# Two-layer residual recurrent network: LSTM followed by tanh RNN

A Trainium2 kernel in raw Bass, and a series of changes to it. Each change is traced through the code, then its result is given.

The kernel runs 512 steps of an LSTM layer whose output is added to its input, and a tanh RNN layer that trails it by four steps and adds its own state. The tensor engine fills PSUM with input products in spans of four steps, plain for the first chunk of 16 steps and through seven half-size products with precomputed sums afterwards, and adds recurrent products of fp16 high and low parts of weights and state. The scalar engine doubles weights, writes biases and seeds into PSUM and evaluates the tanh functions; the vector engine transposes, forms the cell and states, and writes the low parts. The gpsimd engine forms sums of `x_sb` in `x_sums`, and the sync engine loads double-buffered chunks and stores groups of eight steps. The engines are ordered by explicit semaphores, among them `slot_done`, which counts input-product slots, one ahead of the step loop and at most one per step.

## The inputs

The reference program's inputs, by name, type and shape:

~~~text
x: float32 [16, 512, 512]
cond_1024: float32 [16, 512]
L0_cond_Wx: float32 [512, 2048]
L0_cond_Wh: float32 [512, 2048]
L0_cond_b: float32 [2048]
L1_cond_Wx: float32 [512, 512]
L1_cond_Wh: float32 [512, 512]
L1_cond_b: float32 [512]
~~~

## The kernel

This version passes the check below.

~~~python
from contextlib import ExitStack
import numpy as np
import concourse.bass as bass
from concourse import mybir
BATCH, STEPS, DIM = 16, 512, 512
P = 128
SUB = DIM // P
QUADS, QUAD = 4, 32
GATES = 4
HALVES = 2
SUBH = SUB // HALVES
BLOCKS = GATES * SUB
BLOCKSH = BLOCKS // HALVES
COLS, COLSH = BLOCKS * QUAD, BLOCKSH * QUAD
COLS1 = SUB * QUAD
CHUNK = 16
CHUNKS = STEPS // CHUNK
GROUP = 8
GROUPS = STEPS // GROUP
PAIR = 2
PAIRS = STEPS // PAIR
SPAN = 2 * PAIR
SPANS, PER_CHUNK = STEPS // SPAN, CHUNK // SPAN
UNITS_OF_PART = (0, 4, 7, 11, 14)
SLOTS = SPAN * SPANS - 5
STEPS_OF_X_SUMS = (3, 4, 7, 8)
PLAIN = PER_CHUNK
WX0_SUMS_FROM = 5
HIGH_BEHIND = ((0,), (1, 2), (3,), (4,))
Y0_PAIRS = 4
LAG = 4
H_SCALE = 2.0 ** 15
CELL = SUB * BATCH
CELLH = CELL // HALVES
fp32, fp16, i32 = mybir.dt.float32, mybir.dt.float16, mybir.dt.int32
ALU = mybir.AluOpType
ACT = mybir.ActivationFunctionType
def residual_lstm_rnn(nc, xT, h0T, wx0, wh0, b0, wx1, wh1, b1, yT):
    with ExitStack() as ctx:
        def sb(name, shape, dt=fp32):
            return ctx.enter_context(nc.sbuf_tensor(name, shape, dt))
        def pb(name):
            return ctx.enter_context(nc.psum_tensor(name, [P, 512], fp32))
        def sem(name):
            return ctx.enter_context(nc.semaphore(name))
        wx0_sb = sb("wx0_sb", [P, SUB, QUADS, COLS])
        wh0_sb = sb("wh0_sb", [P, SUB, QUADS, COLS])
        wx1_sb = sb("wx1_sb", [P, SUB, QUADS, COLS1])
        wh1_sb = sb("wh1_sb", [P, SUB, QUADS, COLS1])
        wh0_part = [sb(f"wh0_part{i}", [P, SUB, QUADS, COLS], fp16) for i in range(2)]
        wh1_parts = sb("wh1_parts", [P, SUB, QUADS, SUB, 2, QUAD], fp16)
        wx0_sums = sb("wx0_sums", [P, 4, SUBH, QUADS, COLSH])
        b0_sb, b1_sb = sb("b0_sb", [P, COLS]), sb("b1_sb", [P, COLS1])
        b0_diff = sb("b0_diff", [P, COLSH])
        zeros = sb("zeros", [P, 512], fp16)
        ones, identity, diagonal = sb("ones", [P, P]), sb("identity", [P, P]), sb("diagonal", [P, P])
        column = sb("column", [P, P], i32)
        largest_slice, largest_slice1 = sb("largest_slice", [P, SUB]), sb("largest_slice1", [P, SUB])
        largest = [sb(f"largest{l}", [P, 1]) for l in range(2)]
        largest_all = [sb(f"largest_all{l}", [P, 1]) for l in range(2)]
        power = [sb(f"power{l}", [P, 1]) for l in range(2)]
        w_scale = [sb(f"w_scale{l}", [P, 1]) for l in range(2)]
        unscale = [sb(f"unscale{l}", [P, 1]) for l in range(2)]
        partition = sb("partition", [P, 1], i32)
        odd = sb("odd", [P, 1], i32)
        mask, mask_half = sb("mask", [P, PAIR]), sb("mask_half", [P, PAIR])
        mask_scaled = [sb(f"mask_scaled{l}", [P, PAIR]) for l in range(2)]
        h_first = sb("h_first", [P, SUB, 2 * BATCH])
        h0_parts = sb("h0_parts", [P, SUB, 2 * BATCH], fp16)
        h1_parts = sb("h1_parts", [P, SUB, 2 * BATCH], fp16)
        x_sb = sb("x_sb", [P, 2, SUB, CHUNK, BATCH])
        x_sums = sb("x_sums", [P, 2, 4, SUBH, PER_CHUNK, PAIR * BATCH])
        v_sb = sb("v_sb", [P, COLSH])
        c22_sb = [sb(f"c22_sb{i}", [P, COLSH]) for i in range(2)]
        y0 = sb("y0", [P, Y0_PAIRS, SUB, PAIR, BATCH])
        y1 = sb("y1", [P, 2, SUB, GROUP, BATCH])
        turned0 = sb("turned0", [P, HALVES, BLOCKSH, 2 * BATCH])
        gates_cell = sb("gates_cell", [P, HALVES, GATES + 1, CELLH])
        uv = sb("uv", [P, HALVES, 2, CELLH])
        o_scaled = sb("o_scaled", [P, HALVES, CELLH])
        h0_full = sb("h0_full", [P, CELL])
        pre0_sb, tanh_c_sb = sb("pre0_sb", [P, BLOCKSH * BATCH]), sb("tanh_c_sb", [P, CELLH])
        turned1, half1 = sb("turned1", [P, SUB, 4, BATCH]), sb("half1", [P, SUB, 2, BATCH])
        pre1 = sb("pre1", [P, CELL])
        h1_full = sb("h1_full", [P, CELL])
        rec0_first_ps, rec0_second_ps = [pb(f"rec0_first_ps{parity}") for parity in range(2)], pb("rec0_second_ps")
        in0_ps, c1_ps = [pb(f"in0_ps{i}") for i in range(2)], pb("c1_ps")
        rnn_ps, gate_ps = pb("rnn_ps"), pb("gate_ps")
        rec1_ps = rnn_ps[:, 0:2 * COLS1]
        rec1_by_part = rec1_ps.rearrange("p (b w c) -> p b w c", w=2, c=QUAD)
        in1_ps = [rnn_ps[:, (i + 2) * COLS1:(i + 3) * COLS1] for i in range(2)]
        pre0 = [gate_ps[:, 0:BLOCKSH * BATCH], pre0_sb[:, :]]
        z_ps, v_ps = ([in0_ps[i][:, lo:lo + COLSH] for i in range(2)] for lo in (0, COLSH))
        transposed_ps = gate_ps[:, 2 * P:3 * P]
        c11_ps, c12_ps = c1_ps[:, 0:COLSH], c1_ps[:, COLSH:COLS]
        tanh_c = [gate_ps[:, BLOCKSH * BATCH:BLOCKSH * BATCH + CELLH], tanh_c_sb[:, :]]
        wx0_in = [sem(f"wx0_in{k}") for k in range(SUB)]
        wh0_in = [sem(f"wh0_in{k}") for k in range(SUB)]
        wh1_in, wx1_in, b0_in, b1_in, h_in = (sem(n) for n in ("wh1_in", "wx1_in", "b0_in", "b1_in", "h_in"))
        x_first_in, x_in = sem("x_first_in"), [sem(f"x_in{i}") for i in range(2)]
        y1_out = [sem(f"y1_out{i}") for i in range(2)]
        zeroed, h_zeroed, cell_zeroed, numbered = sem("zeroed"), sem("h_zeroed"), sem("cell_zeroed"), sem("numbered")
        banks_begun, b0_doubled, wh0_doubled, wx0_doubled = (
            sem("banks_begun"), sem("b0_doubled"), sem("wh0_doubled"), sem("wx0_doubled"))
        prep, diagonal_done, transposed, masked, scaled = (
            sem("prep"), sem("diagonal_done"), sem("transposed"), sem("masked"), sem("scaled"))
        ones_done, identity_done = sem("ones_done"), sem("identity_done")
        w_high, w_low = sem("w_high"), sem("w_low")
        def sem_by_half(name):
            return [sem(f"{name}_{half}") for half in range(HALVES)]
        wx0_summed, x_summed, b0_diff_done = sem("wx0_summed"), sem("x_summed"), sem("b0_diff_done")
        first_biased, first_done = sem("first_biased"), sem("first_done")
        slot_done, z_biased, v_biased, c11_begun = sem("slot_done"), sem("z_biased"), sem("v_biased"), sem("c11_begun")
        v_copied, c12_begun, c22_done = sem("v_copied"), sem("c12_begun"), sem("c22_done")
        seed0_done = sem_by_half("seed0_done")
        rec0_done, turned0_done, pre0_done = (sem_by_half(n) for n in ("rec0_done", "turned0_done", "pre0_done"))
        gates_done, uv_done, cell_done = (sem_by_half(n) for n in ("gates_done", "uv_done", "cell_done"))
        o_scaled_done, tanh_c_done = sem_by_half("o_scaled_done"), sem_by_half("tanh_c_done")
        h0_full_done, h0_ready = sem_by_half("h0_full_done"), sem_by_half("h0_ready")
        y0_done = sem("y0_done")
        in1_biased, in1_done, seed1_done = sem("in1_biased"), sem("in1_done"), sem("seed1_done")
        rec1_done, turned1_done, pre1_done = sem("rec1_done"), sem("turned1_done"), sem("pre1_done")
        half1_done = sem("half1_done")
        h1_full_done, h1_high, h1_ready, y1_done = (
            sem("h1_full_done"), sem("h1_high"), sem("h1_ready"), sem("y1_done"))
        def rec0_ps(t, half):
            return (rec0_second_ps if half else rec0_first_ps[t % 2])[:, 0:COLSH]
        def slots_until(t):
            return min(t, SLOTS - 1) + 2
        def loads(v):
            return 16 * (v // 2 + 1)
        def g_columns(tile):
            return tile.rearrange("p q (h c) -> p (q h) c", h=HALVES)[:, :, COLSH - SUBH * QUAD:COLSH]
        END = STEPS + LAG + 1
        block = ctx.enter_context(nc.Block())
        @block.sync
        def _(sp):
            sp.dma_start(b0_sb[:, :], b0).then_inc(b0_in, 16)
            for k in range(SUB):
                sp.dma_start(wh0_sb[:, k], wh0[:, k]).then_inc(wh0_in[k], 16)
            sp.dma_start(x_sb[:, 0, :, 0:CHUNK // 2], xT[0, :, :, 0:CHUNK // 2]).then_inc(x_first_in, 16)
            sp.wait_ge(h_zeroed, 1)
            sp.dma_start(h_first[:, :, 0:BATCH], h0T).then_inc(h_in, 16)
            for k in range(SUB):
                sp.dma_start(wx0_sb[:, k], wx0[:, k]).then_inc(wx0_in[k], 16)
            sp.dma_start(b1_sb[:, :], b1).then_inc(b1_in, 16)
            sp.dma_start(x_sb[:, 0, :, CHUNK // 2:CHUNK], xT[0, :, :, CHUNK // 2:CHUNK]).then_inc(x_in[0], 16)
            sp.dma_start(wh1_sb[:, :], wh1).then_inc(wh1_in, 16)
            sp.dma_start(wx1_sb[:, :], wx1).then_inc(wx1_in, 16)
            sp.dma_start(x_sb[:, 1], xT[1]).then_inc(x_in[1], 16)
            for t in range(LAG + 1, END):
                v = t // CHUNK
                if t % CHUNK == 0 and v + 1 < CHUNKS:
                    sp.wait_ge(y0_done, t)
                    sp.wait_ge(slot_done, slots_until(t - 6))
                    sp.dma_start(x_sb[:, (v + 1) % 2], xT[v + 1]).then_inc(x_in[(v + 1) % 2], 16)
                s = t - LAG - 1
                if s % GROUP == GROUP - 1:
                    slot = s // GROUP % 2
                    sp.wait_ge(y1_done, s + 1)
                    sp.dma_start(yT[s // GROUP], y1[:, slot]).then_inc(y1_out[slot], 16)
            for slot in range(2):
                sp.wait_ge(y1_out[slot], 16 * GROUPS // 2)
        @block.gpsimd
        def _(pool):
            nc.gpsimd.memset(zeros[:, :], 0.0).then_inc(zeroed, 1)
            nc.gpsimd.memset(h_first[:, :, :], 0.0).then_inc(h_zeroed, 1)
            nc.gpsimd.memset(gates_cell[:, :, GATES], 0.0).then_inc(cell_zeroed, 1)
            nc.gpsimd.memset(ones[:, :], 1.0).then_inc(ones_done, 1)
            nc.gpsimd.iota(partition[:, :], [[0, 1]], 0, 1).then_inc(numbered, 1)
            nc.gpsimd.iota(column[:, :], [[1, P]], 0, -1).then_inc(numbered, 1)
            def sum_x(v, i):
                x = x_sb[:, v % 2].rearrange("p k (g r t) n -> p r k g (t n)", g=PER_CHUNK, r=2)
                a11, a12, a21, a22 = x[:, 0, 0:SUBH], x[:, 0, SUBH:SUB], x[:, 1, 0:SUBH], x[:, 1, SUBH:SUB]
                sums = x_sums[:, v % 2]
                if i == 0:
                    pool.wait_ge(x_in[v % 2], loads(v))
                    if v >= 3:
                        pool.wait_ge(slot_done, slots_until((v - 1) * CHUNK - 6))
                if i in (1, 3):
                    pool.wait_ge(x_summed, 4 * (v - 1) + i)
                out, one, op, other = ((sums[:, 0], a21, ALU.add, a22), (sums[:, 1], sums[:, 0], ALU.subtract, a11),
                                       (sums[:, 2], a11, ALU.subtract, a21), (sums[:, 3], a12, ALU.subtract, sums[:, 1]))[i]
                nc.gpsimd.tensor_tensor(out, one, other, op).then_inc(x_summed, 1)
            pool.wait_ge(b0_doubled, 1)
            nc.gpsimd.tensor_tensor(b0_diff[:, :], b0_sb[:, COLSH:COLS], b0_sb[:, 0:COLSH], ALU.subtract).then_inc(b0_diff_done, 1)
            for t in range(STEPS):
                v, c = divmod(t, CHUNK)
                if c in STEPS_OF_X_SUMS and v + 1 < CHUNKS:
                    pool.wait_ge(h0_ready[1], t)
                    sum_x(v + 1, STEPS_OF_X_SUMS.index(c))
        @block.tensor
        def _(pe):
            def tiles(out, states, weights):
                for q in range(QUADS):
                    last = nc.tensor.matmul(out[QUAD * q:QUAD * (q + 1)], states, weights(q), start=False, stop=True,
                                            tile_position=(0, QUAD * q), skip_group_check=True)
                return last
            def begin_banks():
                pe.wait_ge(zeroed, 1)
                for bank in (*in0_ps, c1_ps, rnn_ps, *rec0_first_ps, rec0_second_ps):
                    for q in range(QUADS):
                        last = nc.tensor.matmul(bank[QUAD * q:QUAD * (q + 1), :], zeros[:, 0:2 * BATCH], zeros[:, :],
                                                start=True, stop=True, tile_position=(0, QUAD * q))
                last.then_inc(banks_begun, 1)
            def x_pair(g, second, k):
                v, c = divmod(SPAN * g, CHUNK)
                c += PAIR if second else 0
                return x_sb[:, v % 2, k, c:c + PAIR].rearrange("p t n -> p (t n)")
            def x_sum(g, i, k):
                return x_sums[:, g // PER_CHUNK % 2, i, k, g % PER_CHUNK]
            def wx0_block(k_half, half):
                return lambda k, q: wx0_sb[:, k_half * SUBH + k, q, half * COLSH:(half + 1) * COLSH]
            def wx0_sum(i):
                return lambda k, q: wx0_sums[:, i, k, q]
            def sums_ready(g, i):
                pe.wait_ge(x_summed, 4 * (g // PER_CHUNK - 1) + i + 1)
                if g == PLAIN:
                    pe.wait_ge(wx0_summed, SUBH * (i + 1))
            def plain(out, g, second, half, k):
                return tiles(out, x_pair(g, second, k), lambda q: wx0_sb[:, k, q, half * COLSH:(half + 1) * COLSH])
            def first_span():
                pe.wait_ge(x_first_in, 16)
                pe.wait_ge(first_biased, 1)
                for k in range(SUB):
                    pe.wait_ge(wx0_doubled, k + 1)
                    plain(c11_ps, 0, 0, 0, k)
                    last = plain(c12_ps, 0, 0, 1, k)
                    if k == SUB - 1:
                        last.then_inc(first_done, 1)
                    plain(z_ps[0], 0, 1, 0, k)
                    plain(v_ps[0], 0, 1, 1, k)
                    last = plain(z_ps[1], 1, 1, 0, k)
                last.then_inc(slot_done, 1)
            def plain_part(g, part):
                out, second, half = ((z_ps[g % 2], 1, 0), (v_ps[g % 2], 1, 1), (c11_ps, 0, 0), (c12_ps, 0, 1))[part]
                if g == 2 and part == 0:
                    pe.wait_ge(x_in[0], 16)
                for k in range(SUB):
                    last = plain(out, g, second, half, k)
                last.then_inc(slot_done, 1)
            def transpose_largest(l):
                if l == 0:
                    pe.wait_ge(ones_done, 1)
                pe.wait_ge(diagonal_done, l + 1)
                nc.tensor.matmul(transposed_ps, ones[:, :], diagonal[:, :], start=True, stop=True).then_inc(transposed, 1)
            def units(g, first, end):
                z = z_ps[g % 2]
                products = (
                    (z, lambda k: x_pair(g, 0, k), wx0_block(0, 0)),
                    (v_ps[g % 2], lambda k: x_sum(g, 0, k), wx0_sum(0)),
                    (z, lambda k: x_sum(g, 1, k), wx0_sum(1)),
                    (c11_ps, lambda k: x_pair(g, 0, SUBH + k), wx0_block(1, 0)),
                    (z, lambda k: x_sum(g, 2, k), wx0_sum(2)),
                    (c12_ps, lambda k: x_sum(g, 3, k), wx0_block(1, 1)),
                    (z, lambda k: x_pair(g, 1, SUBH + k), wx0_sum(3)),
                )
                sum_of = {1: 0, 2: 1, 4: 2, 5: 3}
                for u in range(first, end):
                    j, k = divmod(u, 2)
                    if k == 0:
                        if j == 0 and g % PER_CHUNK == 0:
                            pe.wait_ge(x_in[g // PER_CHUNK % 2], loads(g // PER_CHUNK))
                        if j in sum_of:
                            sums_ready(g, sum_of[j])
                    out, states, weights = products[j]
                    last = tiles(out, states(k), lambda q: weights(k, q))
                last.then_inc(slot_done, 1)
            def first_recurrent0():
                for half in range(HALVES):
                    pe.wait_ge(seed0_done[half], 1)
                    for k in range(SUB):
                        last = tiles(rec0_ps(0, half), h_first[:, k],
                                     lambda q: wh0_sb[:, k, q, half * COLSH:(half + 1) * COLSH])
                    last.then_inc(rec0_done[half], 1)
            def recurrent0(t):
                for half in range(HALVES):
                    pe.wait_ge(seed0_done[half], t + 1)
                    cols = slice(half * COLSH, (half + 1) * COLSH)
                    for k in range(SUB):
                        if half == 0 and k % SUBH == 0:
                            pe.wait_ge(h0_ready[k // SUBH], t)
                        for part in range(2):
                            last = tiles(rec0_ps(t, half), h0_parts[:, k], lambda q: wh0_part[part][:, k, q, cols])
                    last.then_inc(rec0_done[half], 1)
            def input1(r, half):
                pe.wait_ge(in1_biased, r + 1)
                pe.wait_ge(y0_done, PAIR * (r + 1))
                for k in (range(SUB - 1, SUB) if half else range(SUB - 1)):
                    last = tiles(in1_ps[r % 2], y0[:, r % Y0_PAIRS, k].rearrange("p t n -> p (t n)"), lambda q: wx1_sb[:, k, q])
                if half == HALVES - 1:
                    last.then_inc(in1_done, 1)
            def recurrent1(s):
                if s:
                    pe.wait_ge(h1_ready, s)
                for k in range(SUB):
                    if s:
                        last = tiles(rec1_ps, h1_parts[:, k], lambda q: wh1_parts[:, k, q].rearrange("p b w c -> p (b w c)"))
                    else:
                        last = tiles(rec1_by_part[:, :, 0], h_first[:, k], lambda q: wh1_sb[:, k, q])
                last.then_inc(rec1_done, 1)
            begin_banks()
            transpose_largest(0)
            first_span()
            for t in range(STEPS + LAG):
                if t == 0:
                    pe.wait_ge(h_in, 16)
                    pe.wait_ge(wh0_doubled, SUB)
                    first_recurrent0()
                    pe.wait_ge(seed0_done[0], 2)
                    pe.wait_ge(c11_begun, 1)
                    plain_part(1, 1)
                elif t < STEPS:
                    if t == 1:
                        pe.wait_ge(w_low, 1)
                    if t == 3:
                        pe.wait_ge(h0_ready[0], t)
                        transpose_largest(1)
                    recurrent0(t)
                    if t < SLOTS:
                        g, part = divmod(t + 5, SPAN)
                        pe.wait_ge(seed0_done[0], t + 2)
                        if part == 0:
                            pe.wait_ge(z_biased, g - 1)
                        elif part == 1:
                            pe.wait_ge(c11_begun, g)
                        elif part == 2:
                            pe.wait_ge(c12_begun, g)
                        else:
                            pe.wait_ge(c22_done, g)
                            if g + 1 < SPANS:
                                pe.wait_ge(v_biased, g)
                        if g < PLAIN:
                            plain_part(g, part)
                        else:
                            units(g, UNITS_OF_PART[part], UNITS_OF_PART[part + 1])
                s = t - LAG
                if s >= 0:
                    pe.wait_ge(seed1_done, s + 1)
                    if s % 2 and s // 2 + 2 < PAIRS:
                        pe.wait_ge(in1_biased, s // 2 + 3)
                if 2 <= t < STEPS:
                    if t == 2:
                        pe.wait_ge(wx1_in, 16)
                    r, half = divmod(t - 2, PAIR)
                    input1(r, half)
                elif t == STEPS:
                    for half in range(HALVES):
                        input1(PAIRS - 1, half)
                if s == 0:
                    pe.wait_ge(wh1_in, 16)
                    recurrent1(0)
                elif s > 0:
                    if s == 1:
                        pe.wait_ge(w_low, 3)
                    recurrent1(s)
        @block.vector
        def _(dve):
            def abs_max(out, in_):
                return nc.vector.tensor_reduce(out, in_, mybir.AxisListType.X, ALU.max, apply_absolute_value=True)
            def flat(tile):
                return tile.rearrange("p q c -> p (q c)")
            def largest_of_slice(k):
                dve.wait_ge(wh0_doubled, k + 1)
                return abs_max(largest_slice[:, k:k + 1], flat(wh0_sb[:, k]))
            def make_diagonal(l):
                nc.vector.tensor_scalar(diagonal[:, :], identity[:, :], largest[l][:, :], 2.0 ** -90, ALU.mult,
                                        ALU.max).then_inc(diagonal_done, 1)
            for k in range(SUB - 1):
                largest_of_slice(k)
            dve.wait_ge(numbered, 2)
            nc.vector.tensor_scalar(odd[:, :], partition[:, :], 4, 1, ALU.logical_shift_right,
                                    ALU.bitwise_and).then_inc(prep, 1)
            nc.vector.tensor_scalar(identity[:, :], column[:, :], 0, None, ALU.is_equal).then_inc(identity_done, 1)
            dve.wait_ge(prep, 1)
            nc.vector.tensor_copy(mask[:, 1:2], odd[:, :]).then_inc(prep, 1)
            dve.wait_ge(prep, 2)
            nc.vector.tensor_scalar(mask[:, 0:1], mask[:, 1:2], -1.0, 1.0, ALU.mult, ALU.add).then_inc(masked, 1)
            largest_of_slice(SUB - 1).then_inc(prep, 1)
            dve.wait_ge(prep, 3)
            abs_max(largest[0][:, :], largest_slice[:, :]).then_inc(prep, 1)
            dve.wait_ge(prep, 4)
            dve.wait_ge(identity_done, 1)
            make_diagonal(0)
            def find_scale(l, done):
                dve.wait_ge(transposed, l + 1)
                abs_max(largest_all[l][:, :], transposed_ps).then_inc(prep, 1)
                dve.wait_ge(prep, done + 1)
                nc.vector.tensor_scalar(power[l][:, :].bitcast(i32), largest_all[l][:, :].bitcast(i32), 0x7F800000, None,
                                        ALU.bitwise_and).then_inc(prep, 1)
                dve.wait_ge(prep, done + 2)
                nc.vector.tensor_scalar(w_scale[l][:, :].bitcast(i32), power[l][:, :].bitcast(i32), -1.0,
                                        float((2 * 127 + 14) << 23), ALU.mult, ALU.add).then_inc(prep, 1)
                dve.wait_ge(prep, done + 3)
                dve.wait_ge(masked, 1)
                nc.vector.tensor_scalar(mask_scaled[l][:, :], mask[:, :], w_scale[l][:, :], H_SCALE / (l + 1), ALU.mult, ALU.mult)
                if l == 1:
                    nc.vector.tensor_scalar(mask_half[:, :], mask[:, :], 0.5, None, ALU.mult)
                nc.vector.tensor_scalar(unscale[l][:, :], power[l][:, :], (0.5 if l == 0 else 1.0) * 2.0 ** -14 / H_SCALE, None,
                                        ALU.mult).then_inc(scaled, 1)
                dve.wait_ge(scaled, l + 1)
                return done + 3
            def low_part(w32, l, high, low, high_done):
                dve.wait_ge(w_high, high_done)
                return nc.vector.scalar_tensor_tensor(low, w32, w_scale[l][:, :], high, ALU.mult, ALU.subtract)
            done = find_scale(0, 4)
            for j in range(2 * SUB):
                w32, high, low = (flat(w[:, j // 2, 2 * (j % 2):2 * (j % 2) + 2]) for w in (wh0_sb, *wh0_part))
                last = low_part(w32, 0, high, low, j + 1)
            last.then_inc(w_low, 1)
            def rnn_largest(half):
                if half == 0:
                    dve.wait_ge(wh1_in, 16)
                for k in range(SUBH * half, SUBH * (half + 1)):
                    last = abs_max(largest_slice1[:, k:k + 1], flat(wh1_sb[:, k]))
                if half:
                    last.then_inc(prep, 1)
                    dve.wait_ge(prep, done + 1)
                    abs_max(largest[1][:, :], largest_slice1[:, :]).then_inc(prep, 1)
                    dve.wait_ge(prep, done + 2)
                    make_diagonal(1)
            def rnn_low_parts(half):
                for k in range(SUBH * half, SUBH * (half + 1)):
                    w32 = wh1_sb[:, k].rearrange("p q (b c) -> p (q b) c", c=QUAD)
                    high, low = (wh1_parts[:, k, :, :, w].rearrange("p q b c -> p (q b) c") for w in range(2))
                    last = low_part(w32, 1, high, low, 2 * SUB + k + 1)
                last.then_inc(w_low, 1)
            def sum_wx0(i, k):
                b11, b12 = wx0_sb[:, k, :, 0:COLSH], wx0_sb[:, k, :, COLSH:COLS]
                b21, b22 = wx0_sb[:, SUBH + k, :, 0:COLSH], wx0_sb[:, SUBH + k, :, COLSH:COLS]
                if i == 0:
                    dve.wait_ge(wx0_doubled, SUB)
                if i in (1, 3):
                    dve.wait_ge(wx0_summed, SUBH * (i - 1) + k + 1)
                one, other = ((b12, b11), (b22, wx0_sums[:, 0, k]), (b22, b12), (b21, wx0_sums[:, 1, k]))[i]
                nc.vector.tensor_tensor(wx0_sums[:, i, k], one, other, ALU.subtract).then_inc(wx0_summed, 1)
            def slices(ap):
                return ap.rearrange("p (s n) -> p s n", n=BATCH)
            def turn0(half, t):
                dve.wait_ge(rec0_done[half], t + 1)
                nc.vector.transpose(turned0[:, half].rearrange("p b n -> p (b n)"),
                                    rec0_ps(t, half)).then_inc(turned0_done[half], 1)
            def add0(half, n):
                dve.wait_ge(turned0_done[half], n)
                nc.vector.tensor_tensor(slices(pre0[half]), turned0[:, half, :, 0:BATCH], turned0[:, half, :, BATCH:],
                                        ALU.add).then_inc(pre0_done[half], 1)
            def begin_c12(g, t):
                dve.wait_ge(slot_done, slots_until(t - 1))
                dve.wait_ge(v_copied, g - PLAIN + 1)
                dve.wait_ge(seed0_done[1], t + 1)
                nc.vector.tensor_tensor(c12_ps, z_ps[g % 2], v_sb[:, :], ALU.add).then_inc(c12_begun, 1)
            def finish_c22(g, t):
                dve.wait_ge(slot_done, slots_until(t - 1))
                if g >= 2:
                    dve.wait_ge(seed0_done[1], SPAN * (g - 1))
                nc.vector.tensor_tensor(c22_sb[g % 2][:, :], z_ps[g % 2], v_sb[:, :], ALU.add).then_inc(c22_done, 1)
            def gate_products(half, n):
                dve.wait_ge(gates_done[half], n)
                nc.vector.scalar_tensor_tensor(uv[:, half], gates_cell[:, half, 0:2], 1.0, gates_cell[:, half, 3:5],
                                               ALU.add, ALU.mult).then_inc(uv_done[half], 1)
            def cell(half, n):
                dve.wait_ge(uv_done[half], n)
                nc.vector.scalar_tensor_tensor(gates_cell[:, half, GATES], uv[:, half, 1], 0.5, uv[:, half, 0],
                                               ALU.mult, ALU.add).then_inc(cell_done[half], 1)
            def state_cols(half):
                return slice(half * CELLH, (half + 1) * CELLH), slice(half * SUBH, (half + 1) * SUBH)
            def state_high(half, n):
                cols, subs = state_cols(half)
                dve.wait_ge(tanh_c_done[half], n)
                nc.vector.tensor_tensor(h0_parts[:, subs, 0:BATCH], slices(o_scaled[:, half]), slices(tanh_c[half]), ALU.mult)
            def state_full(half, n):
                cols, subs = state_cols(half)
                nc.vector.tensor_tensor(h0_full[:, cols], o_scaled[:, half], tanh_c[half],
                                        ALU.mult).then_inc(h0_full_done[half], 1)
            def state_low(half, n):
                cols, subs = state_cols(half)
                dve.wait_ge(h0_full_done[half], n)
                nc.vector.tensor_tensor(h0_parts[:, subs, BATCH:], slices(h0_full[:, cols]), h0_parts[:, subs, 0:BATCH],
                                        ALU.subtract).then_inc(h0_ready[half], 1)
            def add_y0(t):
                v = t // CHUNK
                if t % CHUNK == 0:
                    dve.wait_ge(x_in[v % 2], loads(v))
                nc.vector.scalar_tensor_tensor(y0[:, t // PAIR % Y0_PAIRS, :, t % PAIR], slices(h0_full[:, :]), 1.0 / H_SCALE,
                                               x_sb[:, v % 2, :, t % CHUNK], ALU.mult, ALU.add).then_inc(y0_done, 1)
            def turn1(s):
                dve.wait_ge(rec1_done, s + 1)
                nc.vector.transpose(turned1[:, :].rearrange("p b r n -> p (b r n)"), rec1_ps).then_inc(turned1_done, 1)
            def halve1(s):
                dve.wait_ge(turned1_done, s + 1)
                nc.vector.tensor_tensor(half1[:, :, :], turned1[:, :, 0:2], turned1[:, :, 2:4], ALU.add).then_inc(half1_done, 1)
            def add1(s):
                dve.wait_ge(half1_done, s + 1)
                nc.vector.tensor_tensor(slices(pre1[:, :]), half1[:, :, 0], half1[:, :, 1], ALU.add).then_inc(pre1_done, 1)
            def state1_high(s):
                dve.wait_ge(h1_full_done, s + 1)
                nc.vector.tensor_scalar(h1_parts[:, :, 0:BATCH], slices(h1_full[:, :]), H_SCALE, None,
                                        ALU.mult).then_inc(h1_high, 1)
            def state1_low(s):
                dve.wait_ge(h1_high, s + 1)
                nc.vector.scalar_tensor_tensor(h1_parts[:, :, BATCH:], slices(h1_full[:, :]), H_SCALE, h1_parts[:, :, 0:BATCH],
                                               ALU.mult, ALU.subtract).then_inc(h1_ready, 1)
            def add_y1(s):
                slot = s // GROUP % 2
                if s % GROUP == 0 and s >= 2 * GROUP:
                    dve.wait_ge(y1_out[slot], 16 * (s // GROUP // 2))
                nc.vector.tensor_tensor(y1[:, slot, :, s % GROUP], y0[:, s // PAIR % Y0_PAIRS, :, s % PAIR],
                                        slices(h1_full[:, :]), ALU.add).then_inc(y1_done, 1)
            for t in range(END):
                n, s = t + 1, t - LAG - 1
                lstm, rnn = t < STEPS, s >= 0
                g, part = divmod(t + 5, SPAN)
                if t == 0:
                    dve.wait_ge(cell_zeroed, 1)
                sums_early = not lstm or t >= SLOTS or part < 2 or g < PLAIN
                if rnn:
                    turn1(s)
                    if sums_early:
                        halve1(s)
                if lstm and t < SLOTS and g >= PLAIN:
                    if part == 2:
                        begin_c12(g, t)
                    elif part == 3:
                        finish_c22(g, t)
                if lstm:
                    turn0(0, t)
                if rnn:
                    if sums_early:
                        add1(s)
                    else:
                        halve1(s)
                if lstm:
                    add0(0, n)
                if rnn and not sums_early:
                    add1(s)
                if lstm:
                    turn0(1, t)
                    add0(1, n)
                    gate_products(0, n)
                if rnn:
                    state1_high(s)
                if lstm:
                    cell(0, n)
                if rnn:
                    state1_low(s)
                if lstm:
                    gate_products(1, n)
                    state_high(0, n)
                    cell(1, n)
                    state_full(0, n)
                    state_low(0, n)
                    state_high(1, n)
                    state_full(1, n)
                if rnn:
                    add_y1(s)
                if lstm:
                    state_low(1, n)
                    add_y0(t)
                if t < 2:
                    rnn_largest(t)
                elif t == 2:
                    find_scale(1, done + 2)
                elif t in (3, 4):
                    rnn_low_parts(t - 3)
                elif WX0_SUMS_FROM <= t < WX0_SUMS_FROM + 4 * SUBH:
                    sum_wx0((t - WX0_SUMS_FROM) // SUBH, (t - WX0_SUMS_FROM) % SUBH)
        @block.scalar
        def _(act):
            def double(tile):
                return nc.scalar.activation(tile, tile, ACT.Copy, scale=2.0)
            def bias_z(g):
                return nc.scalar.activation(z_ps[g % 2], b0_sb[:, 0:COLSH], ACT.Copy)
            def bias_v(g):
                if g == PLAIN:
                    act.wait_ge(b0_diff_done, 1)
                return nc.scalar.activation(v_ps[g % 2], b0_sb[:, COLSH:COLS] if g < PLAIN else b0_diff[:, :], ACT.Copy)
            def copy_v(g):
                act.wait_ge(c22_done, g - 1)
                nc.scalar.activation(v_sb[:, :], v_ps[g % 2], ACT.Copy).then_inc(v_copied, 1)
            def begin_c11(g):
                return nc.scalar.activation(c11_ps, b0_sb[:, 0:COLSH] if g < PLAIN else z_ps[g % 2], ACT.Copy)
            def bias_c12(g):
                nc.scalar.activation(c12_ps, b0_sb[:, COLSH:COLS], ACT.Copy).then_inc(c12_begun, 1)
            def copy_c22(g):
                nc.scalar.activation(c22_sb[g % 2][:, :], v_ps[g % 2], ACT.Copy).then_inc(c22_done, 1)
            def bias1(r):
                nc.scalar.activation(in1_ps[r % 2], b1_sb[:, :], ACT.Copy).then_inc(in1_biased, 1)
            def flat(tile):
                return tile.rearrange("p q c -> p (q c)")
            def high_part(w32, l, high):
                nc.scalar.activation(high, w32, ACT.Copy, scale=w_scale[l][:, :]).then_inc(w_high, 1)
            def seed0(half, t):
                g, part = divmod(t, SPAN)
                source = ((c11_ps, c12_ps) if part < PAIR else (z_ps[g % 2], c22_sb[g % 2][:, :]))[half]
                if half == 0 and t >= 2:
                    act.wait_ge(turned0_done[0], t - 1)
                if half == 1 and t >= 1:
                    act.wait_ge(turned0_done[1], t)
                own = (mask_scaled[0] if t else mask)[:, t % PAIR:t % PAIR + 1]
                return nc.scalar.activation(rec0_ps(t, half), source, ACT.Copy, scale=own).then_inc(seed0_done[half], 1)
            def in1_by_part(i):
                return in1_ps[i].rearrange("p (b w c) -> p b w c", w=1, c=QUAD).broadcast_to([P, SUB, 2, QUAD])
            def seed1(s):
                act.wait_ge(in1_done, s // PAIR + 1)
                if s:
                    act.wait_ge(turned1_done, s)
                own = (mask_scaled[1] if s else mask_half)[:, s % PAIR:s % PAIR + 1]
                nc.scalar.activation(rec1_by_part, in1_by_part(s // PAIR % 2), ACT.Copy, scale=own).then_inc(seed1_done, 1)
            def tanh1(s):
                act.wait_ge(pre1_done, s + 1)
                nc.scalar.activation(h1_full[:, :], pre1[:, :], ACT.Tanh,
                                     scale=unscale[1][:, :] if s else 1.0).then_inc(h1_full_done, 1)
            def gates(half, t):
                act.wait_ge(pre0_done[half], t + 1)
                nc.scalar.activation(gates_cell[:, half, 0:GATES].rearrange("p g n -> p (g n)"), pre0[half],
                                     ACT.Tanh, scale=unscale[0][:, :] if t else 0.5).then_inc(gates_done[half], 1)
            def o_half(half, t):
                act.wait_ge(gates_done[half], t + 1)
                nc.scalar.activation(o_scaled[:, half], gates_cell[:, half, 2], ACT.Copy, bias=H_SCALE / 2,
                                     scale=H_SCALE / 2).then_inc(o_scaled_done[half], 1)
            def tanh_cell(half, t):
                act.wait_ge(cell_done[half], t + 1)
                nc.scalar.activation(tanh_c[half], gates_cell[:, half, GATES], ACT.Tanh,
                                     scale=0.5).then_inc(tanh_c_done[half], 1)
            act.wait_ge(b0_in, 16)
            double(g_columns(b0_sb[:, :].rearrange("p (q c) -> p q c", q=1))).then_inc(b0_doubled, 1)
            act.wait_ge(banks_begun, 1)
            act.wait_ge(b0_doubled, 1)
            for out, cols in ((c11_ps, 0), (c12_ps, COLSH), (z_ps[0], 0), (v_ps[0], COLSH), (z_ps[1], 0), (v_ps[1], COLSH)):
                last = nc.scalar.activation(out, b0_sb[:, cols:cols + COLSH], ACT.Copy)
            last.then_inc(first_biased, 1)
            for k in range(SUB):
                act.wait_ge(wh0_in[k], 16)
                double(g_columns(wh0_sb[:, k])).then_inc(wh0_doubled, 1)
            def high_of_wh0(j):
                w32, high = (flat(w[:, j // 2, 2 * (j % 2):2 * (j % 2) + 2]) for w in (wh0_sb, wh0_part[0]))
                high_part(w32, 0, high)
            for k in range(SUB):
                act.wait_ge(wx0_in[k], 16)
                double(g_columns(wx0_sb[:, k])).then_inc(wx0_doubled, 1)
                if k == 0:
                    act.wait_ge(scaled, 1)
                for j in HIGH_BEHIND[k]:
                    high_of_wh0(j)
            act.wait_ge(masked, 1)
            act.wait_ge(first_done, 1)
            seed0(0, 0)
            seed0(1, 0)
            for j in range(HIGH_BEHIND[-1][-1] + 1, 2 * SUB):
                high_of_wh0(j)
            act.wait_ge(slot_done, 1)
            nc.scalar.activation(c22_sb[0][:, :], v_ps[0], ACT.Copy)
            act.wait_ge(b1_in, 16)
            for r in range(2):
                bias1(r)
            for t in range(END):
                s = t - LAG
                g, part = divmod(t + 5, SPAN)
                ahead = t < SLOTS
                if t < STEPS:
                    act.wait_ge(slot_done, slots_until(t - 1))
                    if t:
                        seed0(1, t)
                if t < STEPS:
                    if t + 1 < STEPS:
                        seed0(0, t + 1)
                    if part == 0 and g < SPANS:
                        act.wait_ge(seed0_done[0], t + 2)
                        bias_z(g).then_inc(z_biased, 1)
                    elif part == 1 and ahead:
                        act.wait_ge(seed0_done[0], t + 2)
                        if g >= PLAIN:
                            copy_v(g)
                        begin_c11(g).then_inc(c11_begun, 1)
                    elif part == 2 and g < PLAIN:
                        act.wait_ge(seed0_done[1], t + 1)
                        bias_c12(g)
                    elif part == 3:
                        if g < PLAIN:
                            copy_c22(g)
                        if g + 1 < SPANS:
                            bias_v(g + 1).then_inc(v_biased, 1)
                if t in (3, 4):
                    act.wait_ge(scaled, 2)
                    for k in range(SUBH * (t - 3), SUBH * (t - 2)):
                        high_part(wh1_sb[:, k].rearrange("p q (b c) -> p (q b) c", c=QUAD), 1,
                                  wh1_parts[:, k, :, :, 0].rearrange("p q b c -> p (q b) c"))
                if 0 <= s < STEPS:
                    seed1(s)
                if s >= 0 and s % 2 and s // 2 + 2 < PAIRS:
                    act.wait_ge(seed1_done, s + 1)
                    bias1(s // 2 + 2)
                if t < STEPS:
                    gates(0, t)
                if s >= 1:
                    tanh1(s - 1)
                if t < STEPS:
                    o_half(0, t)
                    gates(1, t)
                    tanh_cell(0, t)
                if t < STEPS:
                    o_half(1, t)
                    tanh_cell(1, t)
def kernel(x, cond_1024, L0_cond_Wx, L0_cond_Wh, L0_cond_b, L1_cond_Wx, L1_cond_Wh, L1_cond_b):
    import concourse.bacc as bacc
    from concourse.bass_utils import run_bass_kernel_spmd
    def laid(a, shape, order):
        return np.ascontiguousarray(np.asarray(a).reshape(shape).transpose(order))
    def gates(a):
        a = np.asarray(a)
        return a.reshape(*a.shape[:-1], GATES, HALVES, SUBH * P).swapaxes(-3, -2).reshape(a.shape)
    def in_tiles(w, blocks):
        return laid(w, (SUB, P, blocks, QUADS, QUAD), (1, 0, 3, 2, 4)).reshape(P, SUB, QUADS, blocks * QUAD)
    def on_rows(b, blocks):
        return np.repeat(laid(b, (blocks, QUADS, QUAD), (1, 0, 2)).reshape(QUADS, blocks * QUAD), QUAD, axis=0)
    arrays = {
        "xT": laid(x, (BATCH, CHUNKS, CHUNK, SUB, P), (1, 4, 3, 2, 0)),
        "h0T": laid(cond_1024, (BATCH, SUB, P), (2, 1, 0)),
        "wx0": in_tiles(gates(L0_cond_Wx), BLOCKS),
        "wh0": in_tiles(gates(L0_cond_Wh), BLOCKS),
        "b0": on_rows(gates(L0_cond_b), BLOCKS),
        "wx1": in_tiles(L1_cond_Wx, SUB),
        "wh1": in_tiles(L1_cond_Wh, SUB),
        "b1": on_rows(L1_cond_b, SUB),
    }
    nc = bacc.Bacc("TRN2", target_bir_lowering=False, num_devices=1)
    args = [nc.dram_tensor(n, a.shape, mybir.dt.from_np(a.dtype), kind="ExternalInput").ap() for n, a in arrays.items()]
    out = nc.dram_tensor("yT", (GROUPS, P, SUB, GROUP, BATCH), fp32, kind="ExternalOutput").ap()
    residual_lstm_rnn(nc, *args, out)
    r = run_bass_kernel_spmd(nc, [arrays], core_ids=[0])
    y = np.asarray(r.results[0]["yT"])
    return np.ascontiguousarray(y.transpose(4, 0, 3, 2, 1)).reshape(BATCH, STEPS, DIM)
~~~

## The check

Each version is built for the chip and then run in the instruction-level simulator with its race detector on. The run must end, and the outputs must be finite and agree with the reference within bounds. A version can fail by a data race (a PSUM bank conflict among them), a semaphore race, a deadlock, NaN or inf, wrong values, a read of memory that it has not written, or a refusal by the build. The simulator fills memory that was never written with NaN and refuses most reads of bytes that still belong to an earlier tile.

## Change 1, to the kernel above

~~~diff
--- before.py
+++ after.py
@@ -26,7 +26,6 @@
 STEPS_OF_X_SUMS = (3, 4, 7, 8)
 PLAIN = PER_CHUNK
 WX0_SUMS_FROM = 5
-HIGH_BEHIND = ((0,), (1, 2), (3,), (4,))
 Y0_PAIRS = 4
 LAG = 4
 H_SCALE = 2.0 ** 15
@@ -640,14 +639,13 @@
                 double(g_columns(wx0_sb[:, k])).then_inc(wx0_doubled, 1)
                 if k == 0:
                     act.wait_ge(scaled, 1)
-                for j in HIGH_BEHIND[k]:
+                for j in range(2 * k, 2 * k + (1 if k == SUB - 1 else 2)):
                     high_of_wh0(j)
             act.wait_ge(masked, 1)
             act.wait_ge(first_done, 1)
             seed0(0, 0)
             seed0(1, 0)
-            for j in range(HIGH_BEHIND[-1][-1] + 1, 2 * SUB):
-                high_of_wh0(j)
+            high_of_wh0(2 * SUB - 1)
             act.wait_ge(slot_done, 1)
             nc.scalar.activation(c22_sb[0][:, :], v_ps[0], ACT.Copy)
             act.wait_ge(b1_in, 16)
~~~

The HIGH_BEHIND table goes, and the scalar engine now issues two `high_of_wh0` pieces behind each `wx0_doubled` step, one behind the last, and piece 7 after the two seeds. Two things are to be checked: whether each of the eight pieces is issued exactly once and in order, so that `low_part`'s `w_high` counts name finished pieces, and whether `first_done` can still be reached before `seed0(0, 0)`.

With `SUB = 4`, `range(2 * k, 2 * k + (1 if k == SUB - 1 else 2))` gives pieces 0 and 1 at k = 0, then 2 and 3, then 4 and 5, and piece 6 alone at k = 3. `high_of_wh0(2 * SUB - 1)` adds piece 7 after the seeds. Each `high_part` raises `w_high` by 1, so piece j raises count j + 1, which is what `low_part(w32, 0, high, low, j + 1)` awaits. The layer-1 pieces of steps 3 and 4 follow as 9 to 12, equal to `2 * SUB + k + 1`. Each piece is written once.

`first_done` is raised in `first_span` at k = 3, behind `pe.wait_ge(wx0_doubled, k + 1)`. The scalar engine raises all four `wx0_doubled` counts before it waits for `first_done`. Inside that loop it waits only for `wx0_in` loads and `scaled` 1. `scaled` depends on `transpose_largest(0)`, which stands ahead of `first_span` and needs only `ones_done` and a diagonal built from `wh0_doubled` weights already issued. `high_of_wh0` holds no wait, so the extra pieces ahead of `seed0(0, 0)` close no circle.

Verdict: it passes the check.

Result: the version passed the check.

## Change 2, to the kernel above

This one passes the check and is taken as given; a later change starts from it.

~~~diff
--- before.py
+++ after.py
@@ -24,8 +24,10 @@
 UNITS_OF_PART = (0, 4, 7, 11, 14)
 SLOTS = SPAN * SPANS - 5
 STEPS_OF_X_SUMS = (3, 4, 7, 8)
-PLAIN = PER_CHUNK
-WX0_SUMS_FROM = 5
+PLAIN_CHUNKS = 2
+PLAIN = PLAIN_CHUNKS * PER_CHUNK
+WX0_PIECES = SUBH * QUADS
+DOUBLE_UNTIL = 8
 HIGH_BEHIND = ((0,), (1, 2), (3,), (4,))
 Y0_PAIRS = 4
 LAG = 4
@@ -178,17 +180,31 @@
                     if v >= 3:
                         pool.wait_ge(slot_done, slots_until((v - 1) * CHUNK - 6))
                 if i in (1, 3):
-                    pool.wait_ge(x_summed, 4 * (v - 1) + i)
+                    pool.wait_ge(x_summed, 4 * (v - PLAIN_CHUNKS) + i)
                 out, one, op, other = ((sums[:, 0], a21, ALU.add, a22), (sums[:, 1], sums[:, 0], ALU.subtract, a11),
                                        (sums[:, 2], a11, ALU.subtract, a21), (sums[:, 3], a12, ALU.subtract, sums[:, 1]))[i]
                 nc.gpsimd.tensor_tensor(out, one, other, op).then_inc(x_summed, 1)
+            def sum_wx0(i, k, q):
+                b11, b12 = wx0_sb[:, k, q, 0:COLSH], wx0_sb[:, k, q, COLSH:COLS]
+                b21, b22 = wx0_sb[:, SUBH + k, q, 0:COLSH], wx0_sb[:, SUBH + k, q, COLSH:COLS]
+                if i in (1, 3):
+                    pool.wait_ge(wx0_summed, WX0_PIECES * (i - 1) + QUADS * k + q + 1)
+                one, other = ((b12, b11), (b22, wx0_sums[:, 0, k, q]), (b22, b12), (b21, wx0_sums[:, 1, k, q]))[i]
+                nc.gpsimd.tensor_tensor(wx0_sums[:, i, k, q], one, other, ALU.subtract).then_inc(wx0_summed, 1)
             pool.wait_ge(b0_doubled, 1)
             nc.gpsimd.tensor_tensor(b0_diff[:, :], b0_sb[:, COLSH:COLS], b0_sb[:, 0:COLSH], ALU.subtract).then_inc(b0_diff_done, 1)
-            for t in range(STEPS):
+            pool.wait_ge(wx0_doubled, SUB)
+            piece = 0
+            for t in range(1, STEPS):
                 v, c = divmod(t, CHUNK)
-                if c in STEPS_OF_X_SUMS and v + 1 < CHUNKS:
+                if c in STEPS_OF_X_SUMS and PLAIN_CHUNKS <= v + 1 < CHUNKS:
                     pool.wait_ge(h0_ready[1], t)
                     sum_x(v + 1, STEPS_OF_X_SUMS.index(c))
+                elif piece < 4 * WX0_PIECES:
+                    pool.wait_ge(h0_ready[1], t)
+                    for j in range(2 if t <= DOUBLE_UNTIL else 1):
+                        sum_wx0(piece // WX0_PIECES, piece // QUADS % SUBH, piece % QUADS)
+                        piece += 1
         @block.tensor
         def _(pe):
             def tiles(out, states, weights):
@@ -214,9 +230,9 @@
             def wx0_sum(i):
                 return lambda k, q: wx0_sums[:, i, k, q]
             def sums_ready(g, i):
-                pe.wait_ge(x_summed, 4 * (g // PER_CHUNK - 1) + i + 1)
+                pe.wait_ge(x_summed, 4 * (g // PER_CHUNK - PLAIN_CHUNKS) + i + 1)
                 if g == PLAIN:
-                    pe.wait_ge(wx0_summed, SUBH * (i + 1))
+                    pe.wait_ge(wx0_summed, WX0_PIECES * (i + 1))
             def plain(out, g, second, half, k):
                 return tiles(out, x_pair(g, second, k), lambda q: wx0_sb[:, k, q, half * COLSH:(half + 1) * COLSH])
             def first_span():
@@ -236,6 +252,8 @@
                 out, second, half = ((z_ps[g % 2], 1, 0), (v_ps[g % 2], 1, 1), (c11_ps, 0, 0), (c12_ps, 0, 1))[part]
                 if g == 2 and part == 0:
                     pe.wait_ge(x_in[0], 16)
+                if g == PER_CHUNK and part == 0:
+                    pe.wait_ge(x_in[1], loads(1))
                 for k in range(SUB):
                     last = plain(out, g, second, half, k)
                 last.then_inc(slot_done, 1)
@@ -562,8 +580,6 @@
                     find_scale(1, done + 2)
                 elif t in (3, 4):
                     rnn_low_parts(t - 3)
-                elif WX0_SUMS_FROM <= t < WX0_SUMS_FROM + 4 * SUBH:
-                    sum_wx0((t - WX0_SUMS_FROM) // SUBH, (t - WX0_SUMS_FROM) % SUBH)
         @block.scalar
         def _(act):
             def double(tile):
~~~

## Change 3, on top of change 2

This one passes the check and is taken as given; a later change starts from it.

~~~diff
--- before.py
+++ after.py
@@ -443,15 +443,6 @@
                     high, low = (wh1_parts[:, k, :, :, w].rearrange("p q b c -> p (q b) c") for w in range(2))
                     last = low_part(w32, 1, high, low, 2 * SUB + k + 1)
                 last.then_inc(w_low, 1)
-            def sum_wx0(i, k):
-                b11, b12 = wx0_sb[:, k, :, 0:COLSH], wx0_sb[:, k, :, COLSH:COLS]
-                b21, b22 = wx0_sb[:, SUBH + k, :, 0:COLSH], wx0_sb[:, SUBH + k, :, COLSH:COLS]
-                if i == 0:
-                    dve.wait_ge(wx0_doubled, SUB)
-                if i in (1, 3):
-                    dve.wait_ge(wx0_summed, SUBH * (i - 1) + k + 1)
-                one, other = ((b12, b11), (b22, wx0_sums[:, 0, k]), (b22, b12), (b21, wx0_sums[:, 1, k]))[i]
-                nc.vector.tensor_tensor(wx0_sums[:, i, k], one, other, ALU.subtract).then_inc(wx0_summed, 1)
             def slices(ap):
                 return ap.rearrange("p (s n) -> p s n", n=BATCH)
             def turn0(half, t):
~~~

## Change 4, on top of change 1

~~~diff
--- before.py
+++ after.py
@@ -26,6 +26,7 @@
 STEPS_OF_X_SUMS = (3, 4, 7, 8)
 PLAIN = PER_CHUNK
 WX0_SUMS_FROM = 5
+HIGH_BEHIND = ((0,), (1, 2), (3,), (4,))
 Y0_PAIRS = 4
 LAG = 4
 H_SCALE = 2.0 ** 15
@@ -639,7 +640,7 @@
                 double(g_columns(wx0_sb[:, k])).then_inc(wx0_doubled, 1)
                 if k == 0:
                     act.wait_ge(scaled, 1)
-                for j in range(2 * k, 2 * k + (1 if k == SUB - 1 else 2)):
+                for j in HIGH_BEHIND[k]:
                     high_of_wh0(j)
             act.wait_ge(masked, 1)
             act.wait_ge(first_done, 1)
~~~

HIGH_BEHIND returns and again sets which `high_of_wh0` pieces follow each `wx0_sb` doubling, while the single call for piece `2 * SUB - 1` after the seeds stays. Two things are to be checked: whether the two places together issue all eight pieces of `wh0_part[0]`, and whether `w_high` reaches every count that `low_part` awaits before `w_low` is raised.

`HIGH_BEHIND` is `((0,), (1, 2), (3,), (4,))`, so the loop over k issues pieces 0 to 4. After the seeds stands `high_of_wh0(2 * SUB - 1)`, which is piece 7. The two places issue six of the eight pieces. Pieces 5 and 6 are missing, that is `wh0_part[0][:, 2, 2:4]` and `wh0_part[0][:, 3, 0:2]`.

Each piece raises `w_high` by 1: the loop brings it to 5 and piece 7 brings it to 6. `low_part` awaits `j + 1`, so j = 0 to 4 await 1 to 5 and find their own pieces. j = 5 awaits 6, which piece 7 raises. The vector engine passes and takes `wh0_part[0][:, 2, 2:4]` as `high`, bytes that were never written.

A second fault lies behind it. j = 6 awaits 7, but the scalar engine's next `w_high` comes in step 3, behind `gates(0, 0)`, which awaits `pre0_done[0]` from the vector loop that starts after these low parts. That would deadlock, but j = 5 precedes j = 6 on the vector queue, so the unwritten read is met first.

Verdict: it reads memory that it has not written, or goes out of bounds.

Result: the version read memory that it had not written, or went out of bounds.

~~~text
RuntimeError: Attempt to read data for sbuf tensor wh0_part0 (id: 10) accessed memory that's uninitialized
~~~

## Change 5, on top of change 1

~~~diff
--- before.py
+++ after.py
@@ -570,8 +570,6 @@
             def bias_z(g):
                 return nc.scalar.activation(z_ps[g % 2], b0_sb[:, 0:COLSH], ACT.Copy)
             def bias_v(g):
-                if g == PLAIN:
-                    act.wait_ge(b0_diff_done, 1)
                 return nc.scalar.activation(v_ps[g % 2], b0_sb[:, COLSH:COLS] if g < PLAIN else b0_diff[:, :], ACT.Copy)
             def copy_v(g):
                 act.wait_ge(c22_done, g - 1)
~~~

The scalar engine's wait on `b0_diff_done` before `bias_v(PLAIN)` is removed. Two things are to be checked: whether another semaphore chain orders gpsimd's write of `b0_diff` before the read in `bias_v(PLAIN)` at step 10, and whether the reads of `b0_diff` in later spans are ordered behind that write as well.

gpsimd writes `b0_diff` after `pool.wait_ge(b0_doubled, 1)` and raises `b0_diff_done`. Its earlier semaphores, `zeroed` to `numbered`, belong to memsets and iotas ahead of that write. Its next, `x_summed`, is awaited outside gpsimd only by `sums_ready`, and first for span 4 at tensor step 11. `bias_v(4)` runs at scalar step 10, where `divmod(15, 4)` is (3, 3). By then the scalar engine has awaited `slot_done` up to `slots_until(9)` = 11, a plain slot of span 3 that needs no `x_summed`. What it knows of gpsimd through the vector engine rests on `numbered` and `cell_zeroed`. No chain carries the completion of the `b0_diff` write to this read.

The next read is `bias_v(5)` at step 14, behind `slot_done` 15 from tensor step 13. The tensor engine awaited `x_summed` 1 at step 11, and each gpsimd core takes instructions in order, so this and later reads are ordered behind the write. The first read, which fills `v_ps[0]` for span 4, is not: it races with gpsimd's write.

Verdict: it fails with a data race.

Result: the version failed with a data race.

~~~text
RaceCondition: Single-core race (core 0)
READ(b0_diff) without proper synchronization with prior op WRITE(b0_diff) which is Pool instruction #12, but this READ is only synchronized with Pool instructions through #11.
Prior Instruction I-298 :  PL TensorTensor wait:S[b0_doubled]>=1 out=[dt.float32@b0_diff_set:[[256, 128], [1, 256]]] in=[dt.float32@b0_sb_set+256:[[512, 128], [1, 256]], dt.float32@b0_sb_set:[[512, 128], [1, 256]]] op=AluOpType.subtract  update:S[b0_diff_done]++1
Current Instruction I-79750 : ACT Activation out=[dt.float32@in0_ps0_set+256:[[512, 128], [1, 256]]] in=[dt.float32@b0_diff_set:[[256, 128], [1, 256]], 0, 1, 0] func=ActivationFunctionType.Copy  update:S[v_biased]++1
~~~

## Change 6, on top of change 3

~~~diff
--- before.py
+++ after.py
@@ -252,8 +252,6 @@
                 out, second, half = ((z_ps[g % 2], 1, 0), (v_ps[g % 2], 1, 1), (c11_ps, 0, 0), (c12_ps, 0, 1))[part]
                 if g == 2 and part == 0:
                     pe.wait_ge(x_in[0], 16)
-                if g == PER_CHUNK and part == 0:
-                    pe.wait_ge(x_in[1], loads(1))
                 for k in range(SUB):
                     last = plain(out, g, second, half, k)
                 last.then_inc(slot_done, 1)
~~~

The tensor engine's wait on `x_in[1]` at the first part of span `PER_CHUNK` in `plain_part` is removed. Two things are to be checked: whether another wait orders the load of `x_sb[:, 1]` before the plain products of spans 4 to 7 read it, and whether the `x_in` wait in `units` covers every later chunk from `PLAIN` on.

Span 4 begins at step 11, where `divmod(16, 4)` is (4, 0), and `plain_part(4, 0)` reads `x_sb[:, 1, k, 2:4]`. Chunk 1 is loaded by `sp.dma_start(x_sb[:, 1], xT[1])`, which adds 16 to `x_in[1]`. Up to that step the tensor engine has awaited `x_first_in`, `x_in[0]` 16 and `wx1_in` 16, which belong to other transfers; the Trainium skill's DMA page says that completion is not FIFO per issuing engine. The `z_biased` 3 wait concerns only the scalar engine's bias. gpsimd sums start with chunk 2. The vector engine first awaits `x_in[1]` in `add_y0(16)`, at a step that needs the tensor engine's `recurrent0(16)`, issued after the whole of span 4. No wait orders the load before these products.

From `PLAIN` = 8, `units` awaits `x_in[g // PER_CHUNK % 2]` at each chunk's first span: `x_in[0]` 32 for span 8, `x_in[1]` 32 for span 12. Those chunks are covered. The break is the first plain product of span 4, which may read `x_sb` while the load is still writing it.

Verdict: it fails with a data race.

Result: the version failed with a data race.

~~~text
RaceCondition: Single-core race (core 0)
READ(x_sb) without proper synchronization with prior op WRITE(x_sb) that updates x_in1 to 16, but this READ only waited on x_in1 >= 0. The prior op is SDMA packets on HWDGE queue of SP (qSPDynamicHW) engines 0,1,2,3,4,5,6,7,8,9,10,11,12,13,14,15 (#15 on engine 0).
Prior Instruction I-68 :  SP DMACopy out=[dt.float32@x_sb_set+1024:[[2048, 128], [1, 1024]]] in=[dt.float32@xT_set+131072:[[1024, 128], [1, 1024]]] queue=qSPDynamicHW mode=Copy oob_is_err=True cce_op=AluOpType.bypass single_packet=False ant_dge_precooked=True  update:S[x_in1]+=16
[cut]
~~~

## Change 7, on top of change 1

~~~diff
--- before.py
+++ after.py
@@ -671,7 +671,6 @@
                             copy_v(g)
                         begin_c11(g).then_inc(c11_begun, 1)
                     elif part == 2 and g < PLAIN:
-                        act.wait_ge(seed0_done[1], t + 1)
                         bias_c12(g)
                     elif part == 3:
                         if g < PLAIN:
~~~

The scalar engine's wait on `seed0_done[1]` before `bias_c12` in the plain spans is removed. Two things are to be checked: whether the read of `c12_ps` by `seed0(1, t)` is known to be complete before `bias_c12` overwrites it, and whether `c12_begun` still holds `plain_part`'s matmuls into `c12_ps` behind both that read and the new bias.

Part 2 of span 1 falls at step 1, since `divmod(6, 4)` is (1, 2). The scalar engine issues `seed0(1, 1)`, which reads `c12_ps`, then `seed0(0, 2)`, then `bias_c12(1)`, which overwrites `c12_ps`. In that step it has awaited `slot_done` 2, `turned0_done[1]` 1 and `turned0_done[0]` 1. The slot follows `seed0_done[0]` 2 and `c11_begun` 1; both transposes follow the seeds of step 0. None of them depends on `seed0_done[1]` reaching 2, so the completion of the read by `seed0(1, 1)` is not established.

`c12_begun` 1 is awaited at tensor step 1, and `plain_part(1, 3)` writes `c12_ps` at step 2. `recurrent0(1)` had awaited `seed0_done[1]` 2 before that, so the matmuls follow both read and bias.

The overwrite itself remains a race on `c1_ps`. On the chip `seed0(0, 2)` streams 256 elements between the two, longer than the roughly 93 ns by which the skill's ScalarE page has consecutive ACTIVATEs overlap, but no page states that this distance makes the overwrite safe.

Verdict: it fails with a data race.

Result: the version failed with a data race.

~~~text
RaceCondition: Single-core race (core 0)
WRITE(c1_ps) without proper synchronization with prior op READ(c1_ps) which is Activation instruction #37, but this WRITE is only synchronized with Activation instructions through #34.
Prior Instruction I-79536 : ACT Activation wait:S[turned0_done_1]>=1 out=[dt.float32@rec0_second_ps_set:[[512, 128], [1, 256]]] in=[dt.float32@c1_ps_set+256:[[512, 128], [1, 256]], 0, dt.float32@mask_scaled0_set+1:[[2, 128], [1, 1]], 0] func=ActivationFunctionType.Copy  update:S[seed0_done_1]++1
Current Instruction I-79539 : ACT Activation out=[dt.float32@c1_ps_set+256:[[512, 128], [1, 256]]] in=[dt.float32@b0_sb_set+256:[[512, 128], [1, 256]], 0, 1, 0] func=ActivationFunctionType.Copy  update:S[c12_begun]++1
~~~
